# A change to a kernel

A Trainium2 kernel in raw Bass. Each change is traced through the code before it is run; then its result is given, and at the end why.

## The inputs

From the reference program:

~~~python
kernel_name = 'mk_adaln_d1_jaxref_r8_700f6c'
~~~

The reference program's inputs, by name, type and shape:

~~~text
L0_attn_hidden_states: float32 [4, 1024, 128]
L0_attn_Wqkv: float32 [384, 128]
L0_attn_bqkv: float32 [384]
L0_attn_Wd: float32 [128, 128]
L0_attn_bd: float32 [128]
L0_ffn_Wq: float32 [512, 128]
L0_ffn_keys: float32 [4, 128, 2, 64]
L0_ffn_down_embed: float32 [2048, 128]
L0_ffn_up_embed: float32 [2048, 128]
L0_ffn_Wg: float32 [512, 128]
L0_ffn_Wu: float32 [512, 128]
L0_ffn_Wd: float32 [128, 512]
L0_c: float32 [4, 128]
L0_wmod: float32 [128, 768]
~~~

## The kernel

This version passes the check below. Parts that the changes do not touch are left out, as marked.

~~~python
import concourse.bass as bass
from concourse import mybir
from contextlib import ExitStack
F32 = mybir.dt.float32
BF16 = mybir.dt.bfloat16
U32 = mybir.dt.uint32
ALU = mybir.AluOpType
ACT = mybir.ActivationFunctionType
AX = mybir.AxisListType
B, S, D = 4, 1024, 128
P = 128
NI = S // P
H, HD = 16, 8
G2 = H // 2
SCALE = HD ** -0.5
EPS = 1e-5
INTER, RH, NKEY, NEXP, TOPK = 512, 4, 128, 2048, 8
HALF = 64
NB = 32
NC = P // NB
KR = 48
SLOTS = RH * TOPK + 1
BIG = -1.0e30
C_ID, C_MASK, C_BONES = 0, P, 2 * P
C_COS = C_BONES + H
C_SIN = C_COS + S
C_EYE = C_SIN + S
C_DZ = C_EYE + NB * NB
C_IOTA = C_DZ + HD + 1
C_ALL = C_IOTA + TOPK
# ... lines 31 to 43 left out
    c[:, C_DZ + HD] = 1.0
    c[:, C_IOTA:C_IOTA + TOPK] = np.arange(TOPK)
    return c
def adaln_block(nc, x, wqkv, bqkv, wd, bd, wq, keys, down, up, wg, wu, wd2, cc, wmod, cst_in, out, STOP=3, dbg=None):
    ctx = ExitStack()
    with ctx:
        def sb(name, shape, dt=F32, at=ctx):
            return at.enter_context(nc.sbuf_tensor(name, shape, dt))
        def sem(name):
            return ctx.enter_context(nc.semaphore(name))
        def dram(name, shape, dt):
            return nc.dram_tensor(name, shape, dt, kind="Internal").ap()
# ... lines 56 to 60 left out
        table = dram("table", [NEXP, 2 * D], F32)
        cst = sb("cst", [P, C_ALL])
        xs = sb("xs", [P, B, NI, D])
        mod = sb("mod", [P, B, 6, D])
        wT = sb("wT", [P, 24, D])
        bdrow = sb("bdrow", [1, D])
        ones1 = sb("ones1", [1, P])
        a_all = sb("a_all", [P, B, NI, H, HD + 1])
        ident = cst[:, C_ID:C_ID + P]
        pb = [ctx.enter_context(nc.psum_tensor(f"pb{i}", [P, 1024], F32)) for i in range(4)]
        names = ("w_in", "tab_in", "c_ready", "wt_ps", "wt_sb", "silu_c", "scb", "mod_ps", "mod_sb", "setup_dve", "pool_c",
# ... lines 72 to 76 left out
                 "rd_ready", "rdT_ps", "rdT_sb", "rd_st", "x_ld", "r_ld", "es_ready", "z_ready", "z_st",
                 "vt_ld", "rr_ready", "px_done", "acur", "acc_done",
                 "ac_ready", "at_ps", "at_sb", "y_ps", "h2_ready", "var2", "sd2", "h2T_ps", "h2T_sb", "gu_ps", "sg", "act",
                 "mlp_ps", "q_ps", "q_sb", "sim_ps", "sim_red", "sub_ready", "ex_ready", "idx_ready", "gathered",
                 "dots", "silu_w", "g_free", "out_ready", "out_st", "act_own", "dve", "pool_own", "passed_dve", "passed_pe", "passed_pool")
        s = {n: sem(n) for n in names}
        def link(eng, ins, own, count):
            count[0] += 1
            ins.then_inc(own, 1)
            eng.wait_ge(own, count[0])
        def wait_alone(eng, what, value, passed):
            eng.wait_ge(s[what], value)
            eng.sem_inc(s[passed], 1)
# ... lines 90 to 143 left out
        acur = sb("acur", [P, 2, H, HD], at=att)
        att.close()
        ffn = ctx
        gbuf = sb("gbuf", [P, SLOTS, 2 * D], at=ffn)
        pr = sb("pr", [P, SLOTS, D], at=ffn)
        ac = sb("ac", [P, B, H, HD], at=ffn)
        aT = sb("aT", [P, B, P], at=ffn)
        x1 = sb("x1", [P, B, D], at=ffn)
        tf = sb("tf", [P, B, D], at=ffn)
        h2 = sb("h2", [P, B, D], at=ffn)
        h2T = sb("h2T", [P, B, P], at=ffn)
        st2 = sb("st2", [P, B, 6], at=ffn)
        mv2 = sb("mv2", [P, B, 2], at=ffn)
        sd2 = sb("sd2t", [P, B], at=ffn)
        rs2 = sb("rs2", [P, B], at=ffn)
        sg = sb("sgt", [P, 2, 512], at=ffn)
        hid = sb("hid", [P, 4, B, P], at=ffn)
        qT = sb("qT", [P, 4, B, P], at=ffn)
        sv = sb("sv", [P, 2, B, RH, TOPK], at=ffn)
        iv = sb("iv", [P, 2, B, RH, TOPK], U32, at=ffn)
        ivf = sb("ivf", [P, 2, B * RH, TOPK], at=ffn)
        allsc = sb("allsc", [P, B * RH, TOPK, TOPK], at=ffn)
        scs = sb("scs", [P, B * RH, TOPK], at=ffn)
        pos = sb("pos", [P, B * RH, TOPK], U32, at=ffn)
        pab = sb("pab", [P, 2, B * RH * TOPK], U32, at=ffn)
        pabf = sb("pabf", [P, 2, B * RH * TOPK], at=ffn)
        oh = sb("oh", [P, B * RH * TOPK, TOPK], at=ffn)
        isel = sb("isel", [P, 2, B * RH * TOPK], at=ffn)
        ef = sb("ef", [P, B * RH * TOPK], at=ffn)
        ei = sb("ei", [P, B * RH * TOPK], U32, at=ffn)
        wsub = sb("wsub", [P, B * RH, TOPK], at=ffn)
        wex = sb("wex", [P, B * RH, TOPK], at=ffn)
        wsum = sb("wsum", [P, B * RH], at=ffn)
        wrs = sb("wrs", [P, B * RH], at=ffn)
        coef = sb("coef", [P, B, SLOTS], at=ffn)
        wd_s = sb("wd_s", [P, SLOTS], at=ffn)
        ws = sb("ws", [P, SLOTS], at=ffn)
        er = sb("er", [P, D], at=ffn)
        ot = sb("ot", [P, D], at=ffn)
        print("sbuf left", nc.sbuf_bytes_remaining)
        def chunks_before(i):
            return 4 * sum(2 * (j + 1) for j in range(i))
        def chunk(i, b, n):
            return chunks_before(i) + b * (2 * (i + 1)) + n
        def mcount(i):
            return H * (1 if i < 4 else 2)
        def mlg(i, b, n):
            return 4 * sum(mcount(j) for j in range(i)) + b * mcount(i) + n
        def off(i, b, n):
            return 4 * sum(2 * j for j in range(i)) + b * (2 * i) + n
# ... lines 194 to 201 left out
        rback = pb[3][:, 512:1024].rearrange("p (g q d) -> p g q d", g=4, q=4)
        px = [t.rearrange("p (h d) -> p h d", h=H) for t in (pb[3][:, 512:640], pb[1][:, 0:128])]
        pacc = [t.rearrange("p (h d) -> p h d", h=H) for t in (pb[1][:, 512:640], pb[2][:, 0:128])]
        block = ctx.enter_context(nc.Block())
        NSETUP_IN = [0]
        @block.sync
        def _(sp):
            w = s["w_in"]
            def ld(dst, src):
                sp.dma_start(dst, src).then_inc(w, 16)
                NSETUP_IN[0] += 1
# ... lines 213 to 236 left out
                            sp.dma_start(dst[b, hh, r * HD:(r + 1) * HD, :, :].rearrange("d g s -> (d g) s"),
                                         qkp[64 * hh:64 * hh + 64, qk, part, :]).then_inc(s["parts_st"], 16)
            sp.wait_ge(s["parts_st"], 16 * 24 * B)
            if STOP < 2:
                return
            sp.wait_ge(s["pool_c"], 1)
            sp.sem_inc(s["ed_st"], 16)
            steps = [(i, b) for i in range(NI) for b in range(B)]
# ... lines 245 to 305 left out
                            sp.dma_start(edb[:, m, :, :], ed_d[2 * pair + m].rearrange("j g e i -> j (g e) i")).then_inc(s["vt_ld"], 16)
                            for c in range(NC):
                                sp.dma_start(vtb[c * NB:(c + 1) * NB, m, :, :], zv[2 * pair + m, c]).then_inc(s["vt_ld"], 16)
            if STOP < 3:
                return
            sp.wait_ge(s["tab_in"], 32)
            sp.wait_ge(s["pool_c"], 2)
            sp.dma_start(gbuf[:, SLOTS - 1, :], table[NEXP - 1:NEXP, :].broadcast_to([P, 2 * D])).then_inc(s["tab_in"], 16)
            with sp.Fori(0, NI) as i:
                for t in range(B):
                    sp.wait_ge(s["out_ready"], 4 * i + t + 1)
                    sp.dma_start(out[t, bass.ds(i * P, P), :], ot[:, :]).then_inc(s["out_st"], 16)
            sp.wait_ge(s["out_st"], 16 * B * NI)
        @block.gpsimd
        def _(g):
            nc.gpsimd.memset(ones1[:, :], 1.0).then_inc(s["c_ready"], 1)
            nc.gpsimd.memset(km[:, :, :], 1.0).then_inc(s["c_ready"], 1)
            nc.gpsimd.memset(ke[:, :, :], 1.0).then_inc(s["c_ready"], 1)
            nc.gpsimd.memset(kd[:, :, :], 1.0).then_inc(s["c_ready"], 1)
            nc.gpsimd.memset(qa[:, :, :], 0.0).then_inc(s["c_ready"], 1)
            nc.gpsimd.memset(mx[:, :, :], 0.0).then_inc(s["c_ready"], 1)
            nc.gpsimd.memset(a_all[:, :, :, :, :], 1.0).then_inc(s["c_ready"], 1)
            g.wait_ge(s["c_ready"], 7)
            g.sem_inc(s["pool_c"], 1)
            zero = g.to_reg(0.0)
            last_gathered = g.to_reg(NEXP - 2)
            if STOP < 2:
                return
            for i in range(NI):
                half = (i + 1) // 2
                with g.Fori(0, B) as b:
                    step = 4 * i + b
                    if i:
                        g.wait_ge(s["a_ready"], 4 * i + 1)
                        g.wait_ge(s["av_done"], off(i, b, 0) - 2 * (i - half) + 2)
                        nc.gpsimd.tensor_copy(ast[:, 0:half, :, :], a_all[:, b, 0:half, :, :]).then_inc(s["ast_ready"], 1)
                        if i > half:
                            wait_alone(g, "r_done", step, "passed_pool")
                            nc.gpsimd.tensor_copy(ast[:, half:i, :, :], a_all[:, b, half:i, :, :]).then_inc(s["ast2_ready"], 1)
                    wait_alone(g, "exp_done", chunk(i, b, 1) + 1 + 2, "passed_pool")
                    nc.gpsimd.affine_select(out=ed[:, :, :, :], in_=ed[:, :, :, :], compare_op=ALU.is_ge, fill=zero, base=0,
                                            pattern=[[0, 2], [0, G2], [1, P]], channel_multiplier=-1).then_inc(s["ed_masked"], 1)
            if STOP < 3:
                return
            g.wait_ge(s["a_ready"], 4 * NI + 1)
            nc.gpsimd.memset(gbuf[:, :, :], 0.0).then_inc(s["pool_own"], 1)
            g.wait_ge(s["pool_own"], 1)
            g.sem_inc(s["pool_c"], 1)
            g.wait_ge(s["tab_in"], 48)
            with g.Fori(0, NI) as i:
                g.wait_ge(s["at_ps"], i + 1)
                nc.gpsimd.tensor_copy(ac[:, :, :, :], a_all[:, :, i, :, 0:HD]).then_inc(s["ac_ready"], 1)
                wait_alone(g, "idx_ready", i + 1, "passed_pool")
                for t in range(B):
                    wait_alone(g, "g_free", 4 * i + t + 1, "passed_pool")
                    for k in range(SLOTS - 1):
                        nc.gpsimd.indirect_dma_start(gbuf[:, k, :], None, table,
                                                     bass.IndirectOffsetOnAxis(ei[:, t * 32 + k:t * 32 + k + 1], 0),
                                                     bounds_check=last_gathered, oob_is_err=False).then_inc(s["gathered"], 16)
        @block.scalar
        def _(a):
            a.wait_ge(s["w_in"], 16 * NSETUP_IN[0])
# ... lines 368 to 377 left out
                nc.scalar.activation(v_all[:, b, :, :, :].rearrange("p i h d -> p (i h d)"), pb[0][:, :], ACT.Copy).then_inc(s["v_sb"], 1)
                a.wait_ge(s["ld_ps"], b + 1)
                nc.scalar.activation(ldg[:, b, :, :].rearrange("p i h -> p (i h)"), pb[3][:, 0:NI * H], ACT.Copy).then_inc(s["ld_sb"], 1)
            if STOP < 2:
                return
            a.sem_inc(s["exp_done"], 2)
            def exps(i, b):
                step = 4 * i + b
# ... lines 386 to 410 left out
                            if c == 0:
                                a.wait_ge(s["a_ready"], 4 * i + 2 * pair + 1)
                            nc.scalar.activation(acur[rows, m, :, :], px[m][rows, :, :], ACT.Copy).then_inc(s["acur"], 1)
            if STOP < 3:
                return
            with a.Fori(0, NI) as i:
                a.wait_ge(s["at_ps"], i + 2)
                nc.scalar.activation(aT[:, :, :].rearrange("p b n -> p (b n)"), pb[0][:, 0:512], ACT.Copy).then_inc(s["at_sb"], 1)
                a.wait_ge(s["var2"], i + 1)
                nc.scalar.activation(sd2[:, :], rs2[:, :], ACT.Sqrt).then_inc(s["sd2"], 1)
                a.wait_ge(s["h2T_ps"], i + 1)
                nc.scalar.activation(h2T[:, :, :].rearrange("p b n -> p (b n)"), pb[0][:, 0:512], ACT.Copy).then_inc(s["h2T_sb"], 1)
                for c in range(4):
                    a.wait_ge(s["gu_ps"], 4 * i + c + 1)
                    if c >= 2:
                        a.wait_ge(s["act"], 4 * i + c - 1)
                    nc.scalar.activation(sg[:, c % 2, :], pb[1 + c % 2][:, 0:512], ACT.Silu).then_inc(s["sg"], 1)
                for c in range(4):
                    a.wait_ge(s["q_ps"], 4 * i + c + 1)
                    nc.scalar.activation(qT[:, c, :, :].rearrange("p b n -> p (b n)"), pb[0][:, (c % 2) * 512:(c % 2) * 512 + 512], ACT.Copy).then_inc(s["q_sb"], 1)
                a.wait_ge(s["sub_ready"], i + 1)
                nc.scalar.activation(wex[:, :, :], wsub[:, :, :], ACT.Exp).then_inc(s["ex_ready"], 1)
                for t in range(B):
                    a.wait_ge(s["dots"], 4 * i + t + 1)
                    nc.scalar.activation(ws[:, :], wd_s[:, :], ACT.Silu).then_inc(s["silu_w"], 1)
        @block.tensor
        def _(pe):
            mm = nc.tensor.matmul
            pe.wait_ge(s["w_in"], 16 * NSETUP_IN[0])
# ... lines 440 to 478 left out
                pe.wait_ge(s["v_sb"], b + 1)
                pe.wait_ge(s["ld_sb"], b + 1)
            pe.sem_inc(s["av_done"], 2)
            if STOP < 2:
                return
            def max_units(i, b):
                n = 0
                for h in range(H):
# ... lines 487 to 586 left out
                                                  acur[rows, m, h, :], start=(c == 0 and h == 0), stop=True, skip_group_check=True)
                                last.then_inc(s["acc_done"], 1)
                pe.wait_ge(s["acur"], 16 * (i + 1))
            if STOP < 3:
                return
            pe.sem_inc(s["at_ps"], 1)
            with pe.Fori(0, NI) as i:
                pe.wait_ge(s["ac_ready"], i + 1)
                for t in range(B):
                    last = mm(pb[0][:, t * P:(t + 1) * P], ac[:, t, :, :].rearrange("p h d -> p (h d)"), ident, start=True, stop=True)
                last.then_inc(s["at_ps"], 1)
                pe.wait_ge(s["at_sb"], i + 1)
                for t in range(B):
                    mm(pb[0][:, 512 + t * P:512 + (t + 1) * P], aT[:, t, :], wT[:, 3, :], start=True, stop=False)
                    last = mm(pb[0][:, 512 + t * P:512 + (t + 1) * P], ones1[0:1, :], bdrow[0:1, :], start=False, stop=True)
                last.then_inc(s["y_ps"], 1)
                pe.wait_ge(s["h2_ready"], i + 1)
                for t in range(B):
                    last = mm(pb[0][:, t * P:(t + 1) * P], h2[:, t, :], ident, start=True, stop=True)
                last.then_inc(s["h2T_ps"], 1)
                pe.wait_ge(s["h2T_sb"], i + 1)
                hx = h2T[:, :, :].rearrange("p b n -> p (b n)")
                for c in range(4):
                    if c >= 2:
                        pe.wait_ge(s["act"], 4 * i + c - 1)
                    mm(pb[1 + c % 2][:, 0:512], wT[:, 8 + c, :], hx, start=True, stop=True)
                    mm(pb[1 + c % 2][:, 512:1024], wT[:, 12 + c, :], hx, start=True, stop=True).then_inc(s["gu_ps"], 1)
                for c in range(4):
                    if c >= 2:
                        pe.wait_ge(s["q_sb"], 4 * i + c - 1)
                    mm(pb[0][:, (c % 2) * 512:(c % 2) * 512 + 512], wT[:, 4 + c, :], hx, start=True, stop=True).then_inc(s["q_ps"], 1)
                pe.wait_ge(s["act"], 4 * i + 4)
                for t in range(B):
                    for c in range(4):
                        last = mm(pb[3][:, t * P:(t + 1) * P], hid[:, c, t, :], wT[:, 16 + c, :], start=c == 0, stop=c == 3)
                last.then_inc(s["mlp_ps"], 1)
                pe.wait_ge(s["q_sb"], 4 * i + 4)
                for t in range(B):
                    if t >= 2:
# ... lines 626 to 629 left out
                            last = mm(pb[1 + t % 2][:, e * 512 + c * P:e * 512 + (c + 1) * P], qT[64 * e:64 * e + 64, c, t, :],
                                      wT[64 * e:64 * e + 64, 20 + c, :], start=True, stop=True)
                    last.then_inc(s["sim_ps"], 1)
                pe.wait_ge(s["out_ready"], 4 * i + 4)
        @block.vector
        def _(v):
            V = nc.vector
            n = [0]
            def lk(ins):
                link(v, ins, s["dve"], n)
            def restart():
                v.sem_clear(s["dve"])
                n[0] = 0
# ... lines 643 to 710 left out
                V.tensor_tensor(prod[:, :], qf[:, :], kf[:, :], ALU.mult).then_inc(s["prod_ready"], 1)
                v.wait_ge(s["ld_ps"], b + 1)
                v.wait_ge(s["parts_st"], 16 * 24 * (b + 1))
            if STOP < 2:
                return
            v.sem_inc(s["a_ready"], 1)
            mrow = mx[:, :, :].rearrange("p g (e c) -> p g e c", e=2)
            restart()
# ... lines 719 to 798 left out
                    for m in range(2):
                        v.wait_ge(s["acur"], 8 * two + 7 + m)
                        V.tensor_copy(a_all[:, 2 * pair + m, i, :, 0:HD], acur[:, m, :, :]).then_inc(s["a_ready"], 1)
            if STOP < 3:
                return
            v.sem_inc(s["g_free"], 1)
            with v.Fori(0, NI) as i:
                restart()
                v.wait_ge(s["y_ps"], i + 1)
                lk(V.tensor_tensor(tf[:, :, :].rearrange("p b d -> p b d"), pb[0][:, 512:1024].rearrange("p (b d) -> p b d", b=B), mod[:, :, 2, :], ALU.mult))
                lk(V.tensor_tensor(x1[:, :, :], xs[:, :, i, :], tf[:, :, :], ALU.add))
                for t in range(B):
                    V.bn_stats(st2[:, t, :], x1[:, t, :]).then_inc(s["dve"], 1)
                n[0] += B
                v.wait_ge(s["dve"], n[0])
                for t in range(B):
# ... lines 815 to 818 left out
                v.wait_ge(s["sd2"], i + 1)
                lk(V.reciprocal(rs2[:, :], sd2[:, :]))
                for t in range(B):
                    V.tensor_scalar(h2[:, t, :], x1[:, t, :], mv2[:, t, 0:1], rs2[:, t:t + 1], ALU.subtract, ALU.mult).then_inc(s["dve"], 1)
                n[0] += B
                v.wait_ge(s["dve"], n[0])
                lk(V.tensor_tensor(h2[:, :, :], h2[:, :, :], mod[:, :, 4, :], ALU.mult))
                V.tensor_tensor(h2[:, :, :], h2[:, :, :], mod[:, :, 3, :], ALU.add).then_inc(s["h2_ready"], 1)
                for c in range(4):
                    v.wait_ge(s["sg"], 4 * i + c + 1)
                    V.tensor_tensor(hid[:, c, :, :].rearrange("p b n -> p (b n)"), sg[:, c % 2, :], pb[1 + c % 2][:, 512:1024], ALU.mult).then_inc(s["act"], 1)
                for t in range(B):
                    wait_alone(v, "sim_ps", 4 * i + t + 1, "passed_dve")
                    for q in range(2):
                        for h in range(RH):
# ... lines 834 to 843 left out
                TH = B * RH
                svx = sv[:, 0].rearrange("p t h k -> p (t h) k").unsqueeze(3).broadcast_to([P, TH, TOPK, TOPK])
                svy = sv[:, 1].rearrange("p t h k -> p (t h) k").unsqueeze(2).broadcast_to([P, TH, TOPK, TOPK])
                lk(V.tensor_tensor(allsc[:, :, :, :], svx, svy, ALU.add))
                lk(V.tensor_copy(ivf[:, :, :, :].rearrange("p q t k -> p (q t k)"), iv[:, :, :, :, :].rearrange("p q t h k -> p (q t h k)")))
                for m in range(TH):
                    V.max(scs[:, m, :], allsc[:, m].rearrange("p a c -> p (a c)")).then_inc(s["dve"], 1)
# ... lines 851 to 856 left out
                V.tensor_tensor(wsub[:, :, :], scs[:, :, :], scs[:, :, 0:1].broadcast_to([P, TH, TOPK]), ALU.subtract).then_inc(s["sub_ready"], 1)
                pf = pos[:, :, :].rearrange("p m k -> p (m k)")
                lk(V.tensor_scalar(pab[:, 0, :], pf, 3, None, ALU.logical_shift_right))
                lk(V.tensor_scalar(pab[:, 1, :], pf, 7, None, ALU.bitwise_and))
                lk(V.tensor_copy(pabf[:, :, :], pab[:, :, :]))
                for q in range(2):
                    lk(V.tensor_tensor(oh[:, :, :], pabf[:, q, :].unsqueeze(2).broadcast_to([P, TH * TOPK, TOPK]),
                                       cst[:, C_IOTA:C_IOTA + TOPK].unsqueeze(1).broadcast_to([P, TH * TOPK, TOPK]), ALU.is_equal))
                    o4 = oh[:, :, :].rearrange("p (m k) a -> p m k a", k=TOPK)
                    lk(V.tensor_tensor(o4, o4, ivf[:, q].unsqueeze(2).broadcast_to([P, TH, TOPK, TOPK]), ALU.mult))
                    lk(V.reduce_sum(isel[:, q, :], oh[:, :, :], AX.X))
                lk(V.scalar_tensor_tensor(ef[:, :], isel[:, 0, :], float(NKEY), isel[:, 1, :], ALU.mult, ALU.add))
                lk(V.tensor_scalar(ef[:, :], ef[:, :], float(NEXP - 1), None, ALU.min))
                V.tensor_copy(ei[:, :], ef[:, :]).then_inc(s["idx_ready"], 1)
                v.wait_ge(s["ex_ready"], i + 1)
                lk(V.reduce_sum(wsum[:, :], wex[:, :, :], AX.X))
                lk(V.reciprocal(wrs[:, :], wsum[:, :]))
                lk(V.tensor_tensor(wex[:, :, :], wex[:, :, :], wrs[:, :].unsqueeze(2).broadcast_to([P, TH, TOPK]), ALU.mult))
                wf = wex[:, :, :].rearrange("p (t h) k -> p t (h k)", t=B)
                lk(V.scalar_tensor_tensor(coef[:, :, 0:SLOTS - 1], ef[:, :].rearrange("p (t m) -> p t m", t=B), NEXP - 1.5, wf, ALU.is_lt, ALU.mult))
                lk(V.tensor_tensor(wf, wf, coef[:, :, 0:SLOTS - 1], ALU.subtract))
                lk(V.reduce_sum(coef[:, :, SLOTS - 1:SLOTS], wf, AX.X))
                for t in range(B):
                    v.wait_ge(s["gathered"], 16 * 32 * (4 * i + t + 1))
                    lk(V.tensor_tensor(pr[:, :, :], gbuf[:, :, 0:D], h2[:, t:t + 1, :].broadcast_to([P, SLOTS, D]), ALU.mult))
                    V.reduce_sum(wd_s[:, :], pr[:, :, :], AX.X).then_inc(s["dots"], 1)
                    v.wait_ge(s["silu_w"], 4 * i + t + 1)
                    lk(V.tensor_tensor(ws[:, :], ws[:, :], coef[:, t, :], ALU.mult))
                    lk(V.tensor_tensor(pr[:, :, :], gbuf[:, :, D:2 * D], ws[:, :].unsqueeze(2).broadcast_to([P, SLOTS, D]), ALU.mult))
                    v.sem_inc(s["g_free"], 1)
                    lk(V.reduce_sum(er[:, :], pr[:, :, :].rearrange("p k d -> p d k"), AX.X))
                    if t == 0:
                        v.wait_ge(s["mlp_ps"], i + 1)
                    lk(V.tensor_tensor(er[:, :], er[:, :], pb[3][:, t * P:(t + 1) * P], ALU.add))
                    lk(V.tensor_tensor(er[:, :], er[:, :], mod[:, t, 5, :], ALU.mult))
                    V.tensor_tensor(ot[:, :], er[:, :], x1[:, t, :], ALU.add).then_inc(s["out_ready"], 1)
                    v.wait_ge(s["out_st"], 16 * (4 * i + t + 1))
def kernel(**inputs):
    import numpy as np
    import concourse.bacc as _bacc
    from concourse.bass_utils import run_bass_kernel_spmd as _run
    nc = _bacc.Bacc("TRN2", target_bir_lowering=False, num_devices=1)
    names = ["L0_attn_hidden_states", "L0_attn_Wqkv", "L0_attn_bqkv", "L0_attn_Wd", "L0_attn_bd", "L0_ffn_Wq", "L0_ffn_keys",
             "L0_ffn_down_embed", "L0_ffn_up_embed", "L0_ffn_Wg", "L0_ffn_Wu", "L0_ffn_Wd", "L0_c", "L0_wmod"]
    arrays = {n: np.ascontiguousarray(inputs[n]) for n in names}
    arrays["constants"] = constants()
    args = [nc.dram_tensor(n, a.shape, mybir.dt.from_np(a.dtype), kind="ExternalInput").ap() for n, a in arrays.items()]
    args.append(nc.dram_tensor("out", (B, S, D), F32, kind="ExternalOutput").ap())
    adaln_block(nc, *args)
    r = _run(nc, [arrays], core_ids=[0])
    return r.results[0]["out"]
~~~

## The check

Each version is built for the chip and then run in the instruction-level simulator with its race detector on. The run must end, and the outputs must be finite and agree with the reference within bounds. A version can fail by a data race, a semaphore race, a deadlock, NaN or inf, wrong values, a read of memory that it has not written, or a refusal by the build. The simulator fills memory that was never written with NaN and refuses most reads of bytes that still belong to an earlier tile. The race detector takes semaphore waits and drains, with what follows from them, as order. Queue order serves between TensorE's matmuls and transposes, except in the row-tile case below; on another engine it does not order a compute instruction's write after an earlier compute instruction's read, whatever the distance. It also counts as data races, when nothing orders them, two engines on one PSUM bank and 32-partition quadrant, reads included; two matmuls from different row tiles of one tiling mode into one bank and quadrant; and two Pool instructions in which different Q7 cores both read or both write the same 16 partitions, the cores being counted from each operand's start partition. A wait on an engine's compute instruction covers its earlier compute instructions. Most reads of SBUF or PSUM bytes last written under another tensor's name are refused, padding included.

## Change 1, to the kernel above

~~~diff
--- before.py
+++ after.py
@@ -20,6 +20,7 @@
 NC = P // NB
 KR = 48
 SLOTS = RH * TOPK + 1
+PIECE = SLOTS // 3
 BIG = -1.0e30
 C_ID, C_MASK, C_BONES = 0, P, 2 * P
 C_COS = C_BONES + H
@@ -44,7 +45,7 @@
     c[:, C_DZ + HD] = 1.0
     c[:, C_IOTA:C_IOTA + TOPK] = np.arange(TOPK)
     return c
-def adaln_block(nc, x, wqkv, bqkv, wd, bd, wq, keys, down, up, wg, wu, wd2, cc, wmod, cst_in, out, STOP=3, dbg=None):
+def adaln_block(nc, x, wqkv, bqkv, wd, bd, wq, keys, down, up, wg, wu, wd2, cc, wmod, cst_in, out):
     ctx = ExitStack()
     with ctx:
         def sb(name, shape, dt=F32, at=ctx):
@@ -77,8 +78,8 @@
                  "rd_ready", "rdT_ps", "rdT_sb", "rd_st", "x_ld", "r_ld", "es_ready", "z_ready", "z_st",
                  "vt_ld", "rr_ready", "px_done", "acur", "acc_done",
                  "ac_ready", "at_ps", "at_sb", "y_ps", "h2_ready", "var2", "sd2", "h2T_ps", "h2T_sb", "gu_ps", "sg", "act",
-                 "mlp_ps", "q_ps", "q_sb", "sim_ps", "sim_red", "sub_ready", "ex_ready", "idx_ready", "gathered",
-                 "dots", "silu_w", "g_free", "out_ready", "out_st", "act_own", "dve", "pool_own", "passed_dve", "passed_pe", "passed_pool")
+                 "mlp_ps", "q_ps", "q_sb", "sim_ps", "sim_red", "sub_ready", "ex_ready", "idx_ready", "gathered_even", "gathered_odd",
+                 "dots", "silu_w", "wc_ready", "pu_ready", "pu_used", "up_ps", "g_free", "out_ready", "out_even", "out_odd", "ffn_dve", "dve", "passed_dve", "passed_pe", "passed_pool")
         s = {n: sem(n) for n in names}
         def link(eng, ins, own, count):
             count[0] += 1
@@ -144,42 +145,42 @@
         acur = sb("acur", [P, 2, H, HD], at=att)
         att.close()
         ffn = ctx
-        gbuf = sb("gbuf", [P, SLOTS, 2 * D], at=ffn)
-        pr = sb("pr", [P, SLOTS, D], at=ffn)
-        ac = sb("ac", [P, B, H, HD], at=ffn)
-        aT = sb("aT", [P, B, P], at=ffn)
-        x1 = sb("x1", [P, B, D], at=ffn)
-        tf = sb("tf", [P, B, D], at=ffn)
-        h2 = sb("h2", [P, B, D], at=ffn)
+        gbuf = sb("gbuf", [P, 2, SLOTS, 2 * D], at=ffn)
+        pr = sb("pr", [P, PIECE, D], at=ffn)
+        pu = sb("pu", [P, 2, PIECE, D], at=ffn)
+        h2 = sb("h2", [P, 2, B, D], at=ffn)
         h2T = sb("h2T", [P, B, P], at=ffn)
         st2 = sb("st2", [P, B, 6], at=ffn)
         mv2 = sb("mv2", [P, B, 2], at=ffn)
         sd2 = sb("sd2t", [P, B], at=ffn)
         rs2 = sb("rs2", [P, B], at=ffn)
         sg = sb("sgt", [P, 2, 512], at=ffn)
-        hid = sb("hid", [P, 4, B, P], at=ffn)
         qT = sb("qT", [P, 4, B, P], at=ffn)
         sv = sb("sv", [P, 2, B, RH, TOPK], at=ffn)
         iv = sb("iv", [P, 2, B, RH, TOPK], U32, at=ffn)
         ivf = sb("ivf", [P, 2, B * RH, TOPK], at=ffn)
-        allsc = sb("allsc", [P, B * RH, TOPK, TOPK], at=ffn)
         scs = sb("scs", [P, B * RH, TOPK], at=ffn)
         pos = sb("pos", [P, B * RH, TOPK], U32, at=ffn)
         pab = sb("pab", [P, 2, B * RH * TOPK], U32, at=ffn)
         pabf = sb("pabf", [P, 2, B * RH * TOPK], at=ffn)
-        oh = sb("oh", [P, B * RH * TOPK, TOPK], at=ffn)
         isel = sb("isel", [P, 2, B * RH * TOPK], at=ffn)
         ef = sb("ef", [P, B * RH * TOPK], at=ffn)
-        ei = sb("ei", [P, B * RH * TOPK], U32, at=ffn)
+        ei = sb("ei", [P, 2, B * RH * TOPK], U32, at=ffn)
         wsub = sb("wsub", [P, B * RH, TOPK], at=ffn)
         wex = sb("wex", [P, B * RH, TOPK], at=ffn)
         wsum = sb("wsum", [P, B * RH], at=ffn)
         wrs = sb("wrs", [P, B * RH], at=ffn)
-        coef = sb("coef", [P, B, SLOTS], at=ffn)
+        coef = sb("coef", [P, 2, B, SLOTS], at=ffn)
         wd_s = sb("wd_s", [P, SLOTS], at=ffn)
         ws = sb("ws", [P, SLOTS], at=ffn)
-        er = sb("er", [P, D], at=ffn)
-        ot = sb("ot", [P, D], at=ffn)
+        wc = sb("wc", [P, 2, SLOTS], at=ffn)
+        ot = sb("ot", [P, 2, D], at=ffn)
+        tf = sg[:, 0, :].rearrange("p (b d) -> p b d", b=B)
+        ac = sg[:, 1, :].rearrange("p (b d) -> p b d", b=B)
+        aT = qT[:, 0, :, :]
+        hid = cst[:, C_COS:C_COS + INTER * B].rearrange("p (c b n) -> p c b n", c=4, b=B)
+        allsc = cst[:, C_EYE:C_EYE + B * RH * TOPK * TOPK].rearrange("p (m a c) -> p m a c", a=TOPK, c=TOPK)
+        oh = cst[:, C_EYE:C_EYE + B * RH * TOPK * TOPK].rearrange("p (m a) -> p m a", a=TOPK)
         print("sbuf left", nc.sbuf_bytes_remaining)
         def chunks_before(i):
             return 4 * sum(2 * (j + 1) for j in range(i))
@@ -202,6 +203,13 @@
         rback = pb[3][:, 512:1024].rearrange("p (g q d) -> p g q d", g=4, q=4)
         px = [t.rearrange("p (h d) -> p h d", h=H) for t in (pb[3][:, 512:640], pb[1][:, 0:128])]
         pacc = [t.rearrange("p (h d) -> p h d", h=H) for t in (pb[1][:, 512:640], pb[2][:, 0:128])]
+        gathered, out_st = ("gathered_even", "gathered_odd"), ("out_even", "out_odd")
+        def run_units(eng, unit):
+            with eng.Fori(0, NI // 2 - 1) as two:
+                unit(2 * two, 0, True)
+                unit(2 * two + 1, 1, True)
+            unit(NI - 2, 0, True)
+            unit(NI - 1, 1, False)
         block = ctx.enter_context(nc.Block())
         NSETUP_IN = [0]
         @block.sync
@@ -237,8 +245,6 @@
                             sp.dma_start(dst[b, hh, r * HD:(r + 1) * HD, :, :].rearrange("d g s -> (d g) s"),
                                          qkp[64 * hh:64 * hh + 64, qk, part, :]).then_inc(s["parts_st"], 16)
             sp.wait_ge(s["parts_st"], 16 * 24 * B)
-            if STOP < 2:
-                return
             sp.wait_ge(s["pool_c"], 1)
             sp.sem_inc(s["ed_st"], 16)
             steps = [(i, b) for i in range(NI) for b in range(B)]
@@ -306,16 +312,18 @@
                             sp.dma_start(edb[:, m, :, :], ed_d[2 * pair + m].rearrange("j g e i -> j (g e) i")).then_inc(s["vt_ld"], 16)
                             for c in range(NC):
                                 sp.dma_start(vtb[c * NB:(c + 1) * NB, m, :, :], zv[2 * pair + m, c]).then_inc(s["vt_ld"], 16)
-            if STOP < 3:
-                return
             sp.wait_ge(s["tab_in"], 32)
             sp.wait_ge(s["pool_c"], 2)
-            sp.dma_start(gbuf[:, SLOTS - 1, :], table[NEXP - 1:NEXP, :].broadcast_to([P, 2 * D])).then_inc(s["tab_in"], 16)
+            for w in range(2):
+                sp.dma_start(gbuf[:, w, SLOTS - 1, :], table[NEXP - 1:NEXP, :].broadcast_to([P, 2 * D])).then_inc(s["tab_in"], 16)
+            sp.sem_inc(s["out_even"], 16)
+            sp.sem_inc(s["out_odd"], 16)
             with sp.Fori(0, NI) as i:
                 for t in range(B):
                     sp.wait_ge(s["out_ready"], 4 * i + t + 1)
-                    sp.dma_start(out[t, bass.ds(i * P, P), :], ot[:, :]).then_inc(s["out_st"], 16)
-            sp.wait_ge(s["out_st"], 16 * B * NI)
+                    sp.dma_start(out[t, bass.ds(i * P, P), :], ot[:, t % 2, :]).then_inc(s[out_st[t % 2]], 16)
+            for w in range(2):
+                sp.wait_ge(s[out_st[w]], 16 * (B * NI // 2 + 1))
         @block.gpsimd
         def _(g):
             nc.gpsimd.memset(ones1[:, :], 1.0).then_inc(s["c_ready"], 1)
@@ -329,8 +337,6 @@
             g.sem_inc(s["pool_c"], 1)
             zero = g.to_reg(0.0)
             last_gathered = g.to_reg(NEXP - 2)
-            if STOP < 2:
-                return
             for i in range(NI):
                 half = (i + 1) // 2
                 with g.Fori(0, B) as b:
@@ -345,23 +351,19 @@
                     wait_alone(g, "exp_done", chunk(i, b, 1) + 1 + 2, "passed_pool")
                     nc.gpsimd.affine_select(out=ed[:, :, :, :], in_=ed[:, :, :, :], compare_op=ALU.is_ge, fill=zero, base=0,
                                             pattern=[[0, 2], [0, G2], [1, P]], channel_multiplier=-1).then_inc(s["ed_masked"], 1)
-            if STOP < 3:
-                return
             g.wait_ge(s["a_ready"], 4 * NI + 1)
-            nc.gpsimd.memset(gbuf[:, :, :], 0.0).then_inc(s["pool_own"], 1)
-            g.wait_ge(s["pool_own"], 1)
-            g.sem_inc(s["pool_c"], 1)
-            g.wait_ge(s["tab_in"], 48)
-            with g.Fori(0, NI) as i:
-                g.wait_ge(s["at_ps"], i + 1)
-                nc.gpsimd.tensor_copy(ac[:, :, :, :], a_all[:, :, i, :, 0:HD]).then_inc(s["ac_ready"], 1)
-                wait_alone(g, "idx_ready", i + 1, "passed_pool")
-                for t in range(B):
-                    wait_alone(g, "g_free", 4 * i + t + 1, "passed_pool")
-                    for k in range(SLOTS - 1):
-                        nc.gpsimd.indirect_dma_start(gbuf[:, k, :], None, table,
-                                                     bass.IndirectOffsetOnAxis(ei[:, t * 32 + k:t * 32 + k + 1], 0),
-                                                     bounds_check=last_gathered, oob_is_err=False).then_inc(s["gathered"], 16)
+            nc.gpsimd.memset(gbuf[:, :, :, :], 0.0).then_inc(s["pool_c"], 1)
+            g.wait_ge(s["tab_in"], 64)
+            with g.Fori(0, NI // 2) as two:
+                for u in range(2):
+                    i = 2 * two + u
+                    wait_alone(g, "idx_ready", i + 1, "passed_pool")
+                    for t in range(B):
+                        wait_alone(g, "g_free", 4 * i + t + 1, "passed_pool")
+                        for k in range(SLOTS - 1):
+                            nc.gpsimd.indirect_dma_start(gbuf[:, t % 2, k, :], None, table,
+                                                         bass.IndirectOffsetOnAxis(ei[:, u, t * 32 + k:t * 32 + k + 1], 0),
+                                                         bounds_check=last_gathered, oob_is_err=False).then_inc(s[gathered[t % 2]], 16)
         @block.scalar
         def _(a):
             a.wait_ge(s["w_in"], 16 * NSETUP_IN[0])
@@ -378,8 +380,6 @@
                 nc.scalar.activation(v_all[:, b, :, :, :].rearrange("p i h d -> p (i h d)"), pb[0][:, :], ACT.Copy).then_inc(s["v_sb"], 1)
                 a.wait_ge(s["ld_ps"], b + 1)
                 nc.scalar.activation(ldg[:, b, :, :].rearrange("p i h -> p (i h)"), pb[3][:, 0:NI * H], ACT.Copy).then_inc(s["ld_sb"], 1)
-            if STOP < 2:
-                return
             a.sem_inc(s["exp_done"], 2)
             def exps(i, b):
                 step = 4 * i + b
@@ -411,28 +411,61 @@
                             if c == 0:
                                 a.wait_ge(s["a_ready"], 4 * i + 2 * pair + 1)
                             nc.scalar.activation(acur[rows, m, :, :], px[m][rows, :, :], ACT.Copy).then_inc(s["acur"], 1)
-            if STOP < 3:
-                return
-            with a.Fori(0, NI) as i:
-                a.wait_ge(s["at_ps"], i + 2)
-                nc.scalar.activation(aT[:, :, :].rearrange("p b n -> p (b n)"), pb[0][:, 0:512], ACT.Copy).then_inc(s["at_sb"], 1)
+            def nothing(k):
+                pass
+            def attention_out(i, between):
+                nc.scalar.activation(ac.rearrange("p b (h d) -> p b h d", d=HD), a_all[:, :, i, :, 0:HD], ACT.Copy).then_inc(s["ac_ready"], 1)
+                between(0)
+                a.wait_ge(s["at_ps"], i + 1)
+                nc.scalar.activation(aT.rearrange("p b n -> p (b n)"), pb[0][:, 0:512], ACT.Copy).then_inc(s["at_sb"], 1)
+                between(1)
                 a.wait_ge(s["var2"], i + 1)
                 nc.scalar.activation(sd2[:, :], rs2[:, :], ACT.Sqrt).then_inc(s["sd2"], 1)
+                between(2)
                 a.wait_ge(s["h2T_ps"], i + 1)
                 nc.scalar.activation(h2T[:, :, :].rearrange("p b n -> p (b n)"), pb[0][:, 0:512], ACT.Copy).then_inc(s["h2T_sb"], 1)
+            def gates_queries(i, between):
                 for c in range(4):
                     a.wait_ge(s["gu_ps"], 4 * i + c + 1)
                     if c >= 2:
                         a.wait_ge(s["act"], 4 * i + c - 1)
                     nc.scalar.activation(sg[:, c % 2, :], pb[1 + c % 2][:, 0:512], ACT.Silu).then_inc(s["sg"], 1)
+                    if c < 3:
+                        between(c)
                 for c in range(4):
                     a.wait_ge(s["q_ps"], 4 * i + c + 1)
                     nc.scalar.activation(qT[:, c, :, :].rearrange("p b n -> p (b n)"), pb[0][:, (c % 2) * 512:(c % 2) * 512 + 512], ACT.Copy).then_inc(s["q_sb"], 1)
+            def selection(i, between):
+                for k in range(3):
+                    between(k)
                 a.wait_ge(s["sub_ready"], i + 1)
                 nc.scalar.activation(wex[:, :, :], wsub[:, :, :], ACT.Exp).then_inc(s["ex_ready"], 1)
+            def unit(i, u, more):
                 for t in range(B):
                     a.wait_ge(s["dots"], 4 * i + t + 1)
                     nc.scalar.activation(ws[:, :], wd_s[:, :], ACT.Silu).then_inc(s["silu_w"], 1)
+                    def weigh(k):
+                        if k == 0:
+                            a.wait_ge(s["wc_ready"], 4 * i + t + 1)
+                        a.wait_ge(s["pu_used"], 3 * (4 * i + t) + k + 1)
+                        for m in range(PIECE):
+                            slot = k * PIECE + m
+                            last = nc.scalar.activation(pu[:, (3 * t + k) % 2, m, :], gbuf[:, t % 2, slot, D:2 * D], ACT.Copy,
+                                                        scale=wc[:, t % 2, slot:slot + 1])
+                        last.then_inc(s["pu_ready"], 1)
+                        if k == 2:
+                            a.sem_inc(s["g_free"], 1)
+                    if more and t < 3:
+                        (attention_out, gates_queries, selection)[t](i + 1, weigh)
+                    else:
+                        for k in range(3):
+                            weigh(k)
+            a.sem_inc(s["g_free"], 2)
+            a.wait_ge(s["a_ready"], 4 * NI + 1)
+            attention_out(0, nothing)
+            gates_queries(0, nothing)
+            selection(0, nothing)
+            run_units(a, unit)
         @block.tensor
         def _(pe):
             mm = nc.tensor.matmul
@@ -479,8 +512,6 @@
                 pe.wait_ge(s["v_sb"], b + 1)
                 pe.wait_ge(s["ld_sb"], b + 1)
             pe.sem_inc(s["av_done"], 2)
-            if STOP < 2:
-                return
             def max_units(i, b):
                 n = 0
                 for h in range(H):
@@ -587,13 +618,11 @@
                                                   acur[rows, m, h, :], start=(c == 0 and h == 0), stop=True, skip_group_check=True)
                                 last.then_inc(s["acc_done"], 1)
                 pe.wait_ge(s["acur"], 16 * (i + 1))
-            if STOP < 3:
-                return
-            pe.sem_inc(s["at_ps"], 1)
-            with pe.Fori(0, NI) as i:
+            pe.sem_inc(s["pu_used"], 2)
+            def attention_out(i, u):
                 pe.wait_ge(s["ac_ready"], i + 1)
                 for t in range(B):
-                    last = mm(pb[0][:, t * P:(t + 1) * P], ac[:, t, :, :].rearrange("p h d -> p (h d)"), ident, start=True, stop=True)
+                    last = mm(pb[0][:, t * P:(t + 1) * P], ac[:, t, :], ident, start=True, stop=True)
                 last.then_inc(s["at_ps"], 1)
                 pe.wait_ge(s["at_sb"], i + 1)
                 for t in range(B):
@@ -602,8 +631,9 @@
                 last.then_inc(s["y_ps"], 1)
                 pe.wait_ge(s["h2_ready"], i + 1)
                 for t in range(B):
-                    last = mm(pb[0][:, t * P:(t + 1) * P], h2[:, t, :], ident, start=True, stop=True)
+                    last = mm(pb[0][:, t * P:(t + 1) * P], h2[:, u, t, :], ident, start=True, stop=True)
                 last.then_inc(s["h2T_ps"], 1)
+            def gates_queries(i, u):
                 pe.wait_ge(s["h2T_sb"], i + 1)
                 hx = h2T[:, :, :].rearrange("p b n -> p (b n)")
                 for c in range(4):
@@ -615,11 +645,8 @@
                     if c >= 2:
                         pe.wait_ge(s["q_sb"], 4 * i + c - 1)
                     mm(pb[0][:, (c % 2) * 512:(c % 2) * 512 + 512], wT[:, 4 + c, :], hx, start=True, stop=True).then_inc(s["q_ps"], 1)
+            def selection(i, u):
                 pe.wait_ge(s["act"], 4 * i + 4)
-                for t in range(B):
-                    for c in range(4):
-                        last = mm(pb[3][:, t * P:(t + 1) * P], hid[:, c, t, :], wT[:, 16 + c, :], start=c == 0, stop=c == 3)
-                last.then_inc(s["mlp_ps"], 1)
                 pe.wait_ge(s["q_sb"], 4 * i + 4)
                 for t in range(B):
                     if t >= 2:
@@ -630,7 +657,25 @@
                             last = mm(pb[1 + t % 2][:, e * 512 + c * P:e * 512 + (c + 1) * P], qT[64 * e:64 * e + 64, c, t, :],
                                       wT[64 * e:64 * e + 64, 20 + c, :], start=True, stop=True)
                     last.then_inc(s["sim_ps"], 1)
-                pe.wait_ge(s["out_ready"], 4 * i + 4)
+                for t in range(B):
+                    for c in range(4):
+                        last = mm(pb[0][:, t * P:(t + 1) * P], hid[:, c, t, :], wT[:, 16 + c, :], start=c == 0, stop=c == 3)
+                last.then_inc(s["mlp_ps"], 1)
+            def unit(i, u, more):
+                for t in range(B):
+                    if more and t < 3:
+                        (attention_out, gates_queries, selection)[t](i + 1, 1 - u)
+                    for k in range(3):
+                        pe.wait_ge(s["pu_ready"], 3 * (4 * i + t) + k + 1)
+                        for m in range(PIECE):
+                            last = mm(pb[3][:, (t % 2) * 512:(t % 2) * 512 + D], ident, pu[:, (3 * t + k) % 2, m, :],
+                                      start=k == 0 and m == 0, stop=k == 2 and m == PIECE - 1)
+                        last.then_inc(s["pu_used"], 1)
+                    pe.sem_inc(s["up_ps"], 1)
+            attention_out(0, 0)
+            gates_queries(0, 0)
+            selection(0, 0)
+            run_units(pe, unit)
         @block.vector
         def _(v):
             V = nc.vector
@@ -711,8 +756,6 @@
                 V.tensor_tensor(prod[:, :], qf[:, :], kf[:, :], ALU.mult).then_inc(s["prod_ready"], 1)
                 v.wait_ge(s["ld_ps"], b + 1)
                 v.wait_ge(s["parts_st"], 16 * 24 * (b + 1))
-            if STOP < 2:
-                return
             v.sem_inc(s["a_ready"], 1)
             mrow = mx[:, :, :].rearrange("p g (e c) -> p g e c", e=2)
             restart()
@@ -799,16 +842,12 @@
                     for m in range(2):
                         v.wait_ge(s["acur"], 8 * two + 7 + m)
                         V.tensor_copy(a_all[:, 2 * pair + m, i, :, 0:HD], acur[:, m, :, :]).then_inc(s["a_ready"], 1)
-            if STOP < 3:
-                return
-            v.sem_inc(s["g_free"], 1)
-            with v.Fori(0, NI) as i:
-                restart()
+            def attention_out(i, u):
                 v.wait_ge(s["y_ps"], i + 1)
-                lk(V.tensor_tensor(tf[:, :, :].rearrange("p b d -> p b d"), pb[0][:, 512:1024].rearrange("p (b d) -> p b d", b=B), mod[:, :, 2, :], ALU.mult))
-                lk(V.tensor_tensor(x1[:, :, :], xs[:, :, i, :], tf[:, :, :], ALU.add))
-                for t in range(B):
-                    V.bn_stats(st2[:, t, :], x1[:, t, :]).then_inc(s["dve"], 1)
+                lk(V.tensor_tensor(tf, pb[0][:, 512:1024].rearrange("p (b d) -> p b d", b=B), mod[:, :, 2, :], ALU.mult))
+                lk(V.tensor_tensor(xs[:, :, i, :], xs[:, :, i, :], tf, ALU.add))
+                for t in range(B):
+                    V.bn_stats(st2[:, t, :], xs[:, t, i, :]).then_inc(s["dve"], 1)
                 n[0] += B
                 v.wait_ge(s["dve"], n[0])
                 for t in range(B):
@@ -819,14 +858,16 @@
                 v.wait_ge(s["sd2"], i + 1)
                 lk(V.reciprocal(rs2[:, :], sd2[:, :]))
                 for t in range(B):
-                    V.tensor_scalar(h2[:, t, :], x1[:, t, :], mv2[:, t, 0:1], rs2[:, t:t + 1], ALU.subtract, ALU.mult).then_inc(s["dve"], 1)
+                    V.tensor_scalar(h2[:, u, t, :], xs[:, t, i, :], mv2[:, t, 0:1], rs2[:, t:t + 1], ALU.subtract, ALU.mult).then_inc(s["dve"], 1)
                 n[0] += B
                 v.wait_ge(s["dve"], n[0])
-                lk(V.tensor_tensor(h2[:, :, :], h2[:, :, :], mod[:, :, 4, :], ALU.mult))
-                V.tensor_tensor(h2[:, :, :], h2[:, :, :], mod[:, :, 3, :], ALU.add).then_inc(s["h2_ready"], 1)
+                lk(V.tensor_tensor(h2[:, u, :, :], h2[:, u, :, :], mod[:, :, 4, :], ALU.mult))
+                V.tensor_tensor(h2[:, u, :, :], h2[:, u, :, :], mod[:, :, 3, :], ALU.add).then_inc(s["h2_ready"], 1)
+            def gates(i, u):
                 for c in range(4):
                     v.wait_ge(s["sg"], 4 * i + c + 1)
                     V.tensor_tensor(hid[:, c, :, :].rearrange("p b n -> p (b n)"), sg[:, c % 2, :], pb[1 + c % 2][:, 512:1024], ALU.mult).then_inc(s["act"], 1)
+            def selection(i, u):
                 for t in range(B):
                     wait_alone(v, "sim_ps", 4 * i + t + 1, "passed_dve")
                     for q in range(2):
@@ -844,7 +885,7 @@
                 TH = B * RH
                 svx = sv[:, 0].rearrange("p t h k -> p (t h) k").unsqueeze(3).broadcast_to([P, TH, TOPK, TOPK])
                 svy = sv[:, 1].rearrange("p t h k -> p (t h) k").unsqueeze(2).broadcast_to([P, TH, TOPK, TOPK])
-                lk(V.tensor_tensor(allsc[:, :, :, :], svx, svy, ALU.add))
+                lk(V.tensor_tensor(allsc, svx, svy, ALU.add))
                 lk(V.tensor_copy(ivf[:, :, :, :].rearrange("p q t k -> p (q t k)"), iv[:, :, :, :, :].rearrange("p q t h k -> p (q t h k)")))
                 for m in range(TH):
                     V.max(scs[:, m, :], allsc[:, m].rearrange("p a c -> p (a c)")).then_inc(s["dve"], 1)
@@ -860,37 +901,55 @@
                 lk(V.tensor_scalar(pab[:, 1, :], pf, 7, None, ALU.bitwise_and))
                 lk(V.tensor_copy(pabf[:, :, :], pab[:, :, :]))
                 for q in range(2):
-                    lk(V.tensor_tensor(oh[:, :, :], pabf[:, q, :].unsqueeze(2).broadcast_to([P, TH * TOPK, TOPK]),
+                    lk(V.tensor_tensor(oh, pabf[:, q, :].unsqueeze(2).broadcast_to([P, TH * TOPK, TOPK]),
                                        cst[:, C_IOTA:C_IOTA + TOPK].unsqueeze(1).broadcast_to([P, TH * TOPK, TOPK]), ALU.is_equal))
-                    o4 = oh[:, :, :].rearrange("p (m k) a -> p m k a", k=TOPK)
+                    o4 = oh.rearrange("p (m k) a -> p m k a", k=TOPK)
                     lk(V.tensor_tensor(o4, o4, ivf[:, q].unsqueeze(2).broadcast_to([P, TH, TOPK, TOPK]), ALU.mult))
-                    lk(V.reduce_sum(isel[:, q, :], oh[:, :, :], AX.X))
+                    lk(V.reduce_sum(isel[:, q, :], oh, AX.X))
                 lk(V.scalar_tensor_tensor(ef[:, :], isel[:, 0, :], float(NKEY), isel[:, 1, :], ALU.mult, ALU.add))
                 lk(V.tensor_scalar(ef[:, :], ef[:, :], float(NEXP - 1), None, ALU.min))
-                V.tensor_copy(ei[:, :], ef[:, :]).then_inc(s["idx_ready"], 1)
+                V.tensor_copy(ei[:, u, :], ef[:, :]).then_inc(s["idx_ready"], 1)
+                v.wait_ge(s["mlp_ps"], i + 1)
+                lk(V.tensor_tensor(tf, pb[0][:, 0:512].rearrange("p (b d) -> p b d", b=B), mod[:, :, 5, :], ALU.mult))
+                lk(V.tensor_tensor(xs[:, :, i, :], xs[:, :, i, :], tf, ALU.add))
                 v.wait_ge(s["ex_ready"], i + 1)
                 lk(V.reduce_sum(wsum[:, :], wex[:, :, :], AX.X))
                 lk(V.reciprocal(wrs[:, :], wsum[:, :]))
                 lk(V.tensor_tensor(wex[:, :, :], wex[:, :, :], wrs[:, :].unsqueeze(2).broadcast_to([P, TH, TOPK]), ALU.mult))
                 wf = wex[:, :, :].rearrange("p (t h) k -> p t (h k)", t=B)
-                lk(V.scalar_tensor_tensor(coef[:, :, 0:SLOTS - 1], ef[:, :].rearrange("p (t m) -> p t m", t=B), NEXP - 1.5, wf, ALU.is_lt, ALU.mult))
-                lk(V.tensor_tensor(wf, wf, coef[:, :, 0:SLOTS - 1], ALU.subtract))
-                lk(V.reduce_sum(coef[:, :, SLOTS - 1:SLOTS], wf, AX.X))
-                for t in range(B):
-                    v.wait_ge(s["gathered"], 16 * 32 * (4 * i + t + 1))
-                    lk(V.tensor_tensor(pr[:, :, :], gbuf[:, :, 0:D], h2[:, t:t + 1, :].broadcast_to([P, SLOTS, D]), ALU.mult))
-                    V.reduce_sum(wd_s[:, :], pr[:, :, :], AX.X).then_inc(s["dots"], 1)
+                lk(V.scalar_tensor_tensor(coef[:, u, :, 0:SLOTS - 1], ef[:, :].rearrange("p (t m) -> p t m", t=B), NEXP - 1.5, wf, ALU.is_lt, ALU.mult))
+                lk(V.tensor_tensor(wf, wf, coef[:, u, :, 0:SLOTS - 1], ALU.subtract))
+                lk(V.reduce_sum(coef[:, u, :, SLOTS - 1:SLOTS], wf, AX.X))
+            def finish(i, t):
+                v.wait_ge(s["up_ps"], 4 * i + t + 1)
+                v.wait_ge(s[out_st[t % 2]], 16 * (2 * i + t // 2 + 1))
+                lk(V.tensor_tensor(ot[:, t % 2, :], pb[3][:, (t % 2) * 512:(t % 2) * 512 + D], mod[:, t, 5, :], ALU.mult))
+                V.tensor_tensor(ot[:, t % 2, :], ot[:, t % 2, :], xs[:, t, i, :], ALU.add).then_inc(s["out_ready"], 1)
+            def unit(i, u, more):
+                if u == 0:
+                    restart()
+                for t in range(B):
+                    v.wait_ge(s[gathered[t % 2]], 16 * (SLOTS - 1) * (2 * i + t // 2 + 1))
+                    for k in range(3):
+                        part = slice(k * PIECE, (k + 1) * PIECE)
+                        lk(V.tensor_tensor(pr[:, :, :], gbuf[:, t % 2, part, 0:D], h2[:, u, t:t + 1, :].broadcast_to([P, PIECE, D]), ALU.mult))
+                        ins = V.reduce_sum(wd_s[:, part], pr[:, :, :], AX.X)
+                        if k < 2:
+                            lk(ins)
+                        else:
+                            ins.then_inc(s["dots"], 1)
                     v.wait_ge(s["silu_w"], 4 * i + t + 1)
-                    lk(V.tensor_tensor(ws[:, :], ws[:, :], coef[:, t, :], ALU.mult))
-                    lk(V.tensor_tensor(pr[:, :, :], gbuf[:, :, D:2 * D], ws[:, :].unsqueeze(2).broadcast_to([P, SLOTS, D]), ALU.mult))
-                    v.sem_inc(s["g_free"], 1)
-                    lk(V.reduce_sum(er[:, :], pr[:, :, :].rearrange("p k d -> p d k"), AX.X))
-                    if t == 0:
-                        v.wait_ge(s["mlp_ps"], i + 1)
-                    lk(V.tensor_tensor(er[:, :], er[:, :], pb[3][:, t * P:(t + 1) * P], ALU.add))
-                    lk(V.tensor_tensor(er[:, :], er[:, :], mod[:, t, 5, :], ALU.mult))
-                    V.tensor_tensor(ot[:, :], er[:, :], x1[:, t, :], ALU.add).then_inc(s["out_ready"], 1)
-                    v.wait_ge(s["out_st"], 16 * (4 * i + t + 1))
+                    V.tensor_tensor(wc[:, t % 2, :], ws[:, :], coef[:, u, t, :], ALU.mult).then_inc(s["wc_ready"], 1)
+                    if t:
+                        finish(i, t - 1)
+                    if more and t < 3:
+                        (attention_out, gates, selection)[t](i + 1, 1 - u)
+                finish(i, B - 1)
+            restart()
+            attention_out(0, 0)
+            gates(0, 0)
+            selection(0, 0)
+            run_units(v, unit)
 def kernel(**inputs):
     import numpy as np
     import concourse.bacc as _bacc
~~~

### Trace

**Step 1. Hunks in order.**
- `PIECE = SLOTS // 3` = 11. `STOP` and its early returns go.
- Semaphores: `gathered` and `out_st` are split by parity. `wc_ready`, `pu_ready`, `pu_used`, `up_ps` and `ffn_dve` are new; `act_own` and `pool_own` are dropped.
- Buffers: `gbuf`, `h2`, `ei`, `coef` and `ot` become two-deep; `pu` and `wc` are new. `tf`/`ac` alias `sg`, `aT` aliases `qT`, and `hid`, `allsc`, `oh` alias `cst`.
- `run_units`: a Fori of NI//2-1 = 3 trips of two units, then units 6 and 7.
- SP: two dummy-slot loads, `tab_in` to 64, stores by parity.
- Pool: the `ac` copy is gone; gathers go to `gbuf[:, t % 2]`.
- ACT: the next row's phases are interleaved with `weigh` pieces.
- PE: up-projection sums by identity matmul into `pb[3]`, `mlp` into `pb[0]`.
- DVE: phases split, `finish` delayed by one tile, `xs` updated in place.

**Step 2. Aliased extents.** Does `hid` overrun? INTER*B = 2048 columns from `C_COS`; COS plus SIN is 2*1024. `allsc` and `oh` take 16*64 = 1024 columns from `C_EYE`, and NB*NB = 1024. `C_IOTA` and `ident` stay outside. The names are views of one tensor, so they bring no foreign-name read. They fit.

**Step 3. `sg` and `qT` aliases.** Can ACT write `ac` = `sg[:, 1]` while DVE still reads gate c=3? ACT passes `sub_ready` of that row first, a later DVE instruction. Can silu c=0 overwrite `tf`? It needs `gu_ps`, hence `h2T_sb`, `h2T_ps` and `h2_ready`, which follows the DVE uses of `tf`. `aT` is written after `at_ps`, which follows PE's reads of `qT[:, 0]`. Closed by these waits.

**Step 4. Initial counts.** `tab_in`: 32 + 2*16 = 64, matching `g.wait_ge(s["tab_in"], 64)`. `out_even` starts at 16: tile 0 needs 16, tile 2 needs 32, which comes with the first even store. `pu_used` starts at 2: piece n waits for n+1, so piece n-2 is done, right for two `pu` slots. Twelve pieces per unit keep `(3 * t + k) % 2` alternating. The counts agree.

**Step 5. Sequencer increments.** Does `a.sem_inc(s["g_free"], 1)` order the gathers after ACT's reads of `gbuf`? It follows `last.then_inc(s["pu_ready"], 1)` with no ACT wait on that completion. The Trainium skill's PSUM page says an increment by a sequencer-only instruction can fire while earlier engine work is in flight. The same shape is `pe.sem_inc(s["up_ps"], 1)` after the last matmul into `pb[3]`, which `finish` then reads. Earlier, `v.sem_inc(s["g_free"], 1)` stood behind an `lk` wait. This may be a race; it depends on whether the detector lets the increment cover earlier instructions. It stays open as a possible fault.

**Step 6. Prologue.** `attention_out(0)`, `gates_queries(0)` and `selection(0)` run with `nothing` between phases on ACT. PE waits `ac_ready` 1, then `at_sb`, `h2_ready`, `h2T_sb`; queries c=2,3 wait `q_sb` 1 and 2, which ACT makes after its four silus. `q_sb` ends at 4. The prologue completes.

**Step 7. Unit 0, tile 0.** ACT runs `attention_out(1, weigh)`. Piece 0 waits `pu_used` 1 and piece 1 waits 2, both met by the initial 2. Piece 2 waits 3, which needs PE to consume piece 0. PE first completes `attention_out(1, 1)`, which needs `at_sb` 2 and `h2_ready` 2. ACT has issued `at_sb` and `sd2` before `between(2)`, so DVE reaches `h2_ready`; PE issues the `h2T` matmuls and then consumes pieces 0 and 1. `pu_used` goes to 4, ACT weighs piece 2, and it reaches 5. No cycle here.

**Step 8. Unit 0, tile 1.** Do the interleaved orders still agree? PE at t=1 executes all of `gates_queries(1, 0)` before its first `pe.wait_ge(s["pu_ready"], ...)` of the tile. In it, the third query matmul has `pe.wait_ge(s["q_sb"], 4 * i + c - 1)` with i=1, c=2: `q_sb` 5. The prologue left 4.

ACT at t=1 executes `gates_queries(1, weigh)`:
- silu c=0, then `weigh(0)`: `pu_used` 3*1+0+1 = 4, present value 5, passes.
- silu c=1, then `weigh(1)`: needs 5, passes.
- silu c=2 waits `gu_ps` 7 and `act` 5; PE and DVE supply both.
- `weigh(2)`: needs `pu_used` 3*1+2+1 = 6.

The value is 2 + 3 = 5. The sixth count must come from PE consuming piece 0 of tile 1. PE cannot get there: it stands at `q_sb` 5. The first new `q_sb` increment is in ACT's second loop, after silu c=3, hence after `weigh(2)`.

**Step 9. Any way out of that cycle?** Does another instruction raise `pu_used`? Only `pe.sem_inc(s["pu_used"], 2)` and `last.then_inc(s["pu_used"], 1)` in PE's `unit`. Does another raise `q_sb`? Only ACT's query copies, in the printed code of this phase. DVE gives `wc_ready` before `finish(0, 0)`, then stands in `gates` at the fourth `sg`, which ACT owes after `weigh(2)`. Pool and SP touch neither count. ACT's queue is strict FIFO, and PE's reorder window only pulls LDWEIGHTS forward, so neither passes its wait. The cycle holds on every schedule.

**Step 10. Remaining places.** `selection` runs all three pieces before ACT's `sub_ready` wait, while PE puts `selection` first; its ACT inputs `q_sb` are already made, but piece 2 would merely wait for PE. `pb[3]` bank reuse: `wc` of tile j+2 is issued after `finish` of tile j, so the next start matmul follows that read. `ei[:, 1 - u]` is rewritten after the older gathers were waited for. The left-out lines of bn_aggr and maxima do not touch the two counts at issue, as far as the printed phase shows. An exact space total cannot be formed.

**Step 11. Weighing.** The forecast is a stop in unit 0, tile 1: ACT at `pu_used` 6 and PE at `q_sb` 5 wait on each other, with DVE behind at `sg`. This is certain. The unguarded `g_free` and `up_ps` increments of step 5 occur slightly earlier in time and could be reported as a data race, but that depends on the detector's treatment of `sem_inc`. The deadlock ranks first.

Verdict before the run: it deadlocks (chance of passing: 3 in 100).

### Result

The version failed with a data race.

~~~text
PsumBankConflict: PSUM bank conflict (core 0): DVE READ(pb3) and the earlier PE WRITE(pb3) both use PSUM bank 6, partitions 0-31, and nothing orders them: the earlier instruction is PE instruction #11721 and engine DVE is only synchronized with PE instructions through #11699.
Prior Instruction I-11976 :  PE Matmult out=[dt.float32@pb3_set:[[1024, 128], [1, 128]]] in=[dt.float32@pu_set+1280:[[2816, 128], [1, 128]], dt.float32@cst_set:[[3361, 128], [1, 128]]] start_tensor_calc=False stop_tensor_calc=True tile_size=(128, 128) tile_position=(0, 0)  update:S[pu_used]++1
Current Instruction I-17596 : DVE TensorTensor wait:S[out_even]>=R[DVE_tmp_17593] out=[dt.float32@ot_set:[[256, 128], [1, 128]]] in=[dt.float32@pb3_set:[[1024, 128], [1, 128]], dt.float32@mod_set+640:[[3072, 128], [1, 128]]] op=AluOpType.mult  update:S[dve]++1
~~~

## Trying a fix

Step 5 found this: `up_ps` covers PE only through #11699, not #11721, the last matmul into `pb3`, bank 6, carrying `pu_used`. DVE should wait for that count. ACT's `g_free` increment has the same gap. Steps 8 and 9 found the hidden stop, `pu_used` 6 against `q_sb` 5.

~~~diff
--- before.py
+++ after.py
@@ -431,9 +431,10 @@
                         a.wait_ge(s["act"], 4 * i + c - 1)
                     nc.scalar.activation(sg[:, c % 2, :], pb[1 + c % 2][:, 0:512], ACT.Silu).then_inc(s["sg"], 1)
-                    if c < 3:
+                    if c < 2:
                         between(c)
                 for c in range(4):
                     a.wait_ge(s["q_ps"], 4 * i + c + 1)
                     nc.scalar.activation(qT[:, c, :, :].rearrange("p b n -> p (b n)"), pb[0][:, (c % 2) * 512:(c % 2) * 512 + 512], ACT.Copy).then_inc(s["q_sb"], 1)
+                between(2)
             def selection(i, between):
                 for k in range(3):
@@ -455,4 +456,5 @@
                         last.then_inc(s["pu_ready"], 1)
                         if k == 2:
+                            a.wait_ge(s["pu_ready"], 3 * (4 * i + t) + 3)
                             a.sem_inc(s["g_free"], 1)
                     if more and t < 3:
@@ -672,5 +674,4 @@
                                       start=k == 0 and m == 0, stop=k == 2 and m == PIECE - 1)
                         last.then_inc(s["pu_used"], 1)
-                    pe.sem_inc(s["up_ps"], 1)
             attention_out(0, 0)
             gates_queries(0, 0)
@@ -922,5 +923,5 @@
                 lk(V.reduce_sum(coef[:, u, :, SLOTS - 1:SLOTS], wf, AX.X))
             def finish(i, t):
-                v.wait_ge(s["up_ps"], 4 * i + t + 1)
+                v.wait_ge(s["pu_used"], 3 * (4 * i + t) + 5)
                 v.wait_ge(s[out_st[t % 2]], 16 * (2 * i + t // 2 + 1))
                 lk(V.tensor_tensor(ot[:, t % 2, :], pb[3][:, (t % 2) * 512:(t % 2) * 512 + D], mod[:, t, 5, :], ALU.mult))
~~~

For tile n, `pu_used` 3n+5 is the initial 2 plus all its pieces, so the sum is complete. ACT frees `gbuf` only after its reads. With `between(2)` behind the four query copies, PE gets `q_sb` 5 and 6, consumes piece 0, and `pu_used` reaches 6. In tiles 0 and 2 the printed waits form no cycle. The main risks are a hazard of the new aliases resting on left-out lines, or one that the first stop hid. Chance of passing: 80 in 100.

The patched version passed the check.

The run confirms that the patched version passes, though it was not run on a chip. It cures the bare increments; no hunk was tested alone, so neither the `g_free` race nor the deadlock was shown. The message gives the bound in "`up_ps` covers PE only through #11699" for DVE and does not name `up_ps`. In the try, "all its pieces" is loose: 3n+5 is the initial 2 plus the three pieces of every tile from 0 to n. Given up: piece 2's place before the fourth silu, and ACT issuing past its last reads. The name `up_ps` is left unused.

## Why change 1 failed

The deciding rule is in the Trainium skill's PSUM page: the sequencer waits only until earlier instructions are dispatched, so a bare increment is no completion signal. Before the change, `mlp_ps` rode on the last matmul into `pb[3]`, and `g_free` followed an `lk` wait on the read of `gbuf`. By that page a chip can also raise `PSUM_COLLISION`, and a colliding read mostly gets wrong data (not run).

The trace in hindsight. Step 5 quoted `pe.sem_inc(s["up_ps"], 1)` with the right rule, then left it open as depending on the detector. The stated check takes waits and drains as order, which settles it. Step 9 named `finish(0, 0)`, which DVE executes before the `gates` stall, but did not weigh its read of `pb[3]`. Step 11 granted that the bare increments come earlier, yet ranked the deadlock first, which was wrong.

The deadlock of steps 8 and 9 recounts correctly, but it lies later and no run shows it. Step 8 wrote `gates_queries(1, 0)`; with u = 0 the call passes 1 - u = 1, which changes nothing, as PE's function does not use it. The patched version lacks that cycle by its code, since `between(2)` follows the query copies.

The bare `a.sem_inc(s["g_free"], 1)` of step 5 was a real fault of the same kind by the same rule (not run alone). The patched version puts ACT's wait for its own `pu_ready` before it.

To carry over. When a change signals the end of an engine's work by a separate `sem_inc`, check that a wait for a completion increment of that work, or a drain, stands before it. Otherwise attach the increment to the last instruction, or let the consumer wait for a completion count that the work already carries. Settle that before ranking a later deadlock above it.
